# A change to a kernel

A Trainium2 kernel in raw Bass. Each change is traced through the code before it is run; then its result is given, and at the end why.

## The inputs

From the reference program:

~~~python
kernel_name = 'mk_conv_preact_d2_conv_nchw64_r2_a839ab'
~~~

The reference program's inputs, by name, type and shape:

~~~text
x: float32 [32, 32, 56, 56]
L0_conv_weight: float32 [32, 3136, 288]
L0_conv_bias: float32 [32, 3136]
L1_conv_W_emb: float32 [32, 32]
L1_conv_b_emb: float32 [32]
L1_conv_W_att: float32 [64, 1]
L1_conv_b_att: float32 [1]
L1_conv_W_conv: float32 [64, 32]
L1_conv_b_conv: float32 [32]
L1_conv_gamma: float32 [32]
L1_conv_beta: float32 [32]
~~~

## The kernel

This version passes the check below. Parts that the changes do not touch are left out, as marked.

~~~python
from contextlib import ExitStack
import concourse.bass as bass
from concourse import mybir
FP32 = mybir.dt.float32
U32 = mybir.dt.uint32
ALU = mybir.AluOpType
ACT = mybir.ActivationFunctionType
AX = mybir.AxisListType
BATCH, C, H, W = 32, 32, 56, 56
N = H * W
K = 3
IN_DIM = C * K * K
NEIGHBOURS = 16
P = 128
PER = P // C
GROUPS = BATCH // PER
HP, WP = H + 2, W + 2
EPS = 1e-5
CH = 448
NCH = N // CH
QN = N // PER
QH = H // PER
ROWLEN = C + 2
TCOLS = 112
TSTEP = N // TCOLS
def gate(engine, sem, value, passed):
    engine.wait_ge(sem, value)
    engine.sem_inc(passed, 1)
# ... lines 29 to 31 left out
        enter = stack.enter_context
# ... lines 33 to 43 left out
        cleared = enter(nc.semaphore("n0_cleared"))
        chain = enter(nc.semaphore("n0_chain"))
# ... lines 46 to 112 left out
def convolve(nc, weight, xg, conv):
# ... lines 114 to 116 left out
    with ExitStack() as stack:
        enter = stack.enter_context
# ... lines 119 to 122 left out
        ident = enter(nc.sbuf_tensor("ident_c", [P, P], FP32))
        w_ps = enter(nc.psum_tensor("w_ps", [P, 2, 512], FP32))
        conv_ps = enter(nc.psum_tensor("conv_ps", [P, 2, SLOTS, P], FP32))
# ... lines 126 to 130 left out
        turned = enter(nc.semaphore("c_turned"))
# ... lines 132 to 135 left out
        passed = enter(nc.semaphore("c_passed"))
# ... lines 137 to 151 left out
            def body(row, before, j, r, u):
                if u is None:
                    sp.wait_ge(multiplied, row * W + W)
                    for k in range(K):
                        sp.dma_start(windows[k:KC:K, r, :, :],
                                     xg_rows[:, bass.ds(row + k, PER, QH), :]).then_inc(win_loaded[r], 16)
                    return
                sp.wait_ge(turned, before + SLOTS)
                for q in range(PER):
                    at = (row * W + j * (2 * SLOTS) + (u * SLOTS + q * QN)) * IN_DIM
                    sp.dma_start(w_in[C * q:C * (q + 1), u, :, :].rearrange("o s i -> o (s i)"),
                                 weight_rows[:, bass.ds(at, SLOTS * IN_DIM)]).then_inc(w_loaded[u], 16)
# ... lines 164 to 180 left out
            def turn(before, s, u):
                pe.wait_ge(wt_ready, before + (s + 1))
                for k in range(K):
                    last = nc.tensor.transpose(w_ps[0:KC, s % 2, k * P:(k + 1) * P], w_in[:, u, s, k::K], ident[:])
                last.then_inc(turned, 1)
            def body(row, before, j, r, u):
                if u is None:
                    gate(pe, win_loaded[r], (row - r) * (8 * K) + 16 * K, passed)
                    return
                pe.wait_ge(w_loaded[u], (row * CHUNKS + j) * (16 * PER) + 16 * PER)
                turn(before, 0, u)
                pe.wait_ge(copied, (row * CHUNKS + j) * 2 + (u + 1))
                for s in range(SLOTS):
                    if s + 1 < SLOTS:
                        turn(before, s + 1, u)
                    pe.wait_ge(wt_ready, before + (s + 1 + WT_FREE))
                    for k in range(K):
                        x_k = windows[:, r, :, :].rearrange("p q (b w) -> p q b w", w=WP)[:, :, :, bass.ds(j * (2 * SLOTS) + (u * SLOTS + s + k), 1)]
                        last = nc.tensor.matmul(conv_ps[:, u, s, :], w_turned[:, s, k * P:(k + 1) * P], x_k,
                                                start=k == 0, stop=k == K - 1)
                    last.then_inc(multiplied, 1)
# ... lines 202 to 205 left out
            def body(row, before, j, r, u):
                if u is None:
                    return
                for s in range(SLOTS):
                    act.wait_ge(turned, before + (s + 1 + TURN_FREE))
                    act.wait_ge(multiplied, before + (s - SLOTS + 1 + MUL_FREE))
                    nc.scalar.activation(w_turned[:, s, :], w_ps[0:KC, s % 2, 0:K * P], ACT.Copy).then_inc(wt_ready, 1)
# ... lines 213 to 216 left out
            def body(row, before, j, r, u):
                if u is None:
                    return
                dve.wait_ge(multiplied, before + (SLOTS + MUL_FREE))
                for q in range(PER):
                    rows = slice(C * q, C * (q + 1))
                    last = nc.vector.tensor_copy(
                        conv_sb[rows, :, bass.ds(row * W + (j * (2 * SLOTS) + u * SLOTS), SLOTS)],
                        conv_ps[rows, u, :, C * q:C * q + BATCH].rearrange("p s b -> p b s"))
                last.then_inc(copied, 1)
            each_half(dve, body)
def prepare(nc, x, conv, bias, W_emb, W_att, feat, unit, base, half_sq, table):
    conv_rows, base_rows = conv.rearrange("b c n -> (b c) n"), base.rearrange("b c n -> (b c) n")
    x_rows = x.rearrange("b c h w -> (b c) (h w)")
    TBANK = 3
    TBANKS = -(-TSTEP // TBANK)
    TRING = 4
    TW = PER * ROWLEN
    STORES = 2 + 3 * PER
    with ExitStack() as stack:
        enter = stack.enter_context
# ... lines 238 to 253 left out
        table_ps = enter(nc.psum_tensor("table_ps", [P, TRING, 512], FP32))
        const_loaded = enter(nc.semaphore("p_const"))
        cleared = enter(nc.semaphore("p_cleared"))
        shares_made = enter(nc.semaphore("p_shares"))
        const_ready = enter(nc.semaphore("p_ready"))
        chain = enter(nc.semaphore("p_chain"))
        chain_act = enter(nc.semaphore("p_chain_act"))
# ... lines 261 to 359 left out
        def _(act):
            act.wait_ge(const_ready, 1)
            with act.Fori(0, GROUPS // 2) as i:
                for par in range(2):
# ... lines 364 to 369 left out
                    act.wait_ge(half_made, g * NCH + 1)
                    act.wait_ge(feat_ready, g + 1)
                    nc.scalar.activation(squares[:, :], feat_sb[:, par, :], ACT.Square,
                                         accum_out=col(par, sumsq)).then_inc(chain_act, 1)
# ... lines 374 to 376 left out
                    nc.scalar.activation(unit_sb[:, par, :], feat_sb[:, par, :], ACT.Copy,
# ... lines 378 to 384 left out
                    for c0, n in ((0, 4), (4, 3)):
                        act.wait_ge(half_made, g * NCH + (c0 + n + 1))
                        nc.scalar.activation(half_sb[:, c0 * CH:(c0 + n) * CH].rearrange("p (a b) -> p a b", b=CH),
                                             half_ps[0:PER, 0:n, 0:CH], ACT.Copy).then_inc(half_ready, 1)
                    act.sem_clear(chain_act)
        @block.tensor
        def _(pe):
            pe.wait_ge(const_loaded, 16 * (2 * PER + 2))
            nc.tensor.matmul(half_ps[:, 0, 0:2], w_emb_t[:].rearrange("k b c -> k (b c)"), w_att[:], start=True, stop=True).then_inc(shares_made, 1)
            pe.sem_inc(half_made, 1)
            pe.wait_ge(const_ready, 1)
            with pe.Fori(0, GROUPS // 2) as i:
                for par in range(2):
                    g = i * 2 + par
                    pe.wait_ge(feat_ready, g + 1)
                    for t in range(TBANKS):
# ... lines 401 to 404 left out
                        for k in range(t * TBANK, min((t + 1) * TBANK, TSTEP)):
                            at = (k - t * TBANK) * TW
                            last = nc.tensor.matmul(table_ps[0:TCOLS, t % TRING, at:at + TW],
                                                    feat_sb[:, par, k::TSTEP], to_table[:].rearrange("p b c -> p (b c)"),
                                                    start=True, stop=True)
                        last.then_inc(table_made, 1)
                    pe.wait_ge(squares_ready, g + 1)
                    for c in range(NCH):
                        pe.wait_ge(half_ready, g * 2 + (1 if c < 4 else 2))
                        nc.tensor.matmul(half_ps[0:PER, c % 4, 0:CH], halves[:], squares[:, c * CH:(c + 1) * CH],
                                         start=True, stop=True).then_inc(half_made, 1)
        @block.gpsimd
        def _(pool):
            pool.sem_inc(half_ready, 1)
            pool.sem_inc(table_ready, 1)
            pool.wait_ge(cleared, 1)
            nc.gpsimd.affine_select(out=to_table[:, :, 0:C], in_=to_table[:, :, 0:C], compare_op=ALU.not_equal, fill=1.0,
                                    base=0, pattern=[[-C, PER], [-1, C]], channel_multiplier=1).then_inc(cleared, 1)
            with pool.Fori(0, GROUPS // 2) as i:
                for par in range(2):
                    g = i * 2 + par
                    pool.wait_ge(stored[par], (i + 1) * (16 * STORES))
                    pool.dma_start(x1_sb[:, par, :], conv_rows[bass.ds(g * P, P), :]).then_inc(loaded[par], 16)
                    pool.dma_start(x_sb[:, par, :], x_rows[bass.ds(g * P, P), :]).then_inc(loaded[par], 16)
                    pool.wait_ge(feat_ready, g + 1)
                    nc.gpsimd.tensor_tensor(x_sb[:, par, :], x1_sb[:, par, :], feat_sb[:, par, :], ALU.add).then_inc(base_ready, 1)
TILES = PER * N // P
# ... lines 432 to 456 stand in the diff
    NB = len(BANKS)
    LAST = NB * BANK
    KD = C + 2
    F0 = 64
# ... lines 461 to 479 stand in the diff
        total = enter(nc.sbuf_tensor("total", [P, 2], FP32))
        inverse = enter(nc.sbuf_tensor("inverse", [P, 1], FP32))
        attn = enter(nc.sbuf_tensor("attn", [P, NEIGHBOURS], FP32))
        weighted = enter(nc.sbuf_tensor("weighted", [P, NEIGHBOURS, C], FP32))
        summed = enter(nc.sbuf_tensor("summed", [P, 2, C], FP32))
        y_sb = enter(nc.sbuf_tensor("y_sb", [C, 2, N], FP32))
        ident = enter(nc.sbuf_tensor("ident_a", [P, P], FP32))
# ... lines 487 to 490 left out
        att_bias = enter(nc.sbuf_tensor("att_bias", [P, 1], FP32))
        to_y = enter(nc.sbuf_tensor("to_y", [F0 + C, C], FP32))
        ps = enter(nc.psum_tensor("psum", [P, 8 * BANK], FP32))
        cleared = enter(nc.semaphore("a_cleared"))
# ... lines 495 to 498 left out
        ident_ready = enter(nc.semaphore("a_ident"))
        half0_loaded = enter(nc.semaphore("a_half0"))
        half1_loaded = enter(nc.semaphore("a_half1"))
        scored = enter(nc.semaphore("a_scored"))
        scores_in = enter(nc.semaphore("a_scores_in"))
# ... lines 504 to 509 stand in the diff
        pe_passed = enter(nc.semaphore("a_pe_passed"))
        dve_passed = enter(nc.semaphore("a_dve_passed"))
        near0a = enter(nc.semaphore("a_near0a"))
        near0b = enter(nc.semaphore("a_near0b"))
        near1a = enter(nc.semaphore("a_near1a"))
        near1b = enter(nc.semaphore("a_near1b"))
        logits_ready = enter(nc.semaphore("a_logits"))
        exp_ready = enter(nc.semaphore("a_exp"))
        summed_ready = enter(nc.semaphore("a_summed"))
        sums_turned = enter(nc.semaphore("a_turned"))
        sums_in = enter(nc.semaphore("a_sums_in"))
        y_made = enter(nc.semaphore("a_y_made"))
        y_in = enter(nc.semaphore("a_y_in"))
        y_stored0 = enter(nc.semaphore("a_y_stored0"))
        y_stored1 = enter(nc.semaphore("a_y_stored1"))
        chain = enter(nc.semaphore("a_chain"))
# ... lines 526 to 537 stand in the diff
                sp.dma_start(att_own[C:C + 1, :], b_att.rearrange("(k o) -> k o", o=1)).then_inc(const_loaded, 16)
                sp.dma_start(att_other[0:C, :], W_att[C:2 * C, :]).then_inc(const_loaded, 16)
                sp.dma_start(to_y[0:C, :], W_conv[0:C, :]).then_inc(const_loaded, 16)
                sp.dma_start(to_y[C:C + 1, :], b_conv.rearrange("(o k) -> o k", o=1)).then_inc(const_loaded, 16)
                sp.dma_start(to_y[F0:F0 + C, :], W_conv[C:2 * C, :]).then_inc(const_loaded, 16)
            def load_half(g, half):
                sp.wait_ge(y_made, g * YG + (half + 1) * (YG // 2))
                cols = slice(half * 2 * N, (half + 1) * 2 * N)
                at = bass.ds(g * COLS + half * 2 * N, 2 * N)
# ... lines 547 to 583 stand in the diff
        def _(pe):
            pe.sem_inc(y_made, YG)
            pe.sem_inc(scored, STAGE_FREE)
            pe.wait_ge(const_loaded, 16 * 7)
            pe.wait_ge(spread_ready, 1)
            nc.tensor.matmul(ps[:, 0:1], spread[:], att_own[:], start=True, stop=False)
# ... lines 590 to 628 stand in the diff
            act.sem_inc(sums_in, SUMS_FREE)
            act.sem_inc(y_in, Y_FREE)
            for par in range(2):
# ... lines 632 to 668 stand in the diff
        def _(dve):
            dve.sem_inc(scores_free, SCORES_FREE)
            dve.sem_inc(near_free, NEAR_FREE)
            dve.sem_inc(sums_turned, SUMMED_FREE)
# ... lines 673 to 678 stand in the diff
            dve.wait_ge(const_loaded, 16 * 7)
# ... lines 680 to 763 stand in the diff
    out_rows = out.rearrange("b c h w -> (b c) (h w)")
    with ExitStack() as stack:
        enter = stack.enter_context
        y_all = enter(nc.sbuf_tensor("y_all", [P, GROUPS, N], FP32))
        base_sb = enter(nc.sbuf_tensor("base_sb", [P, 4, N], FP32))
        stats = enter(nc.sbuf_tensor("stats_o", [P, GROUPS * NCH, 6], FP32))
# ... lines 770 to 774 left out
        cleared = enter(nc.semaphore("o_cleared"))
        const_loaded = enter(nc.semaphore("o_const"))
        average_ready = enter(nc.semaphore("o_average"))
        chain = enter(nc.semaphore("o_chain"))
# ... lines 779 to 783 left out
        y_loaded = [enter(nc.semaphore(f"o_y{g}")) for g in range(GROUPS)]
        base_loaded = [enter(nc.semaphore(f"o_b{g}")) for g in range(GROUPS)]
        stored = [enter(nc.semaphore(f"o_s{g}")) for g in range(GROUPS)]
# ... lines 787 to 791 left out
        def _(sp):
            for b in range(PER):
                for i, src in enumerate((gamma, beta)):
                    sp.dma_start(affine[C * b:C * (b + 1), i:i + 1], src.rearrange("(c o) -> c o", o=1)).then_inc(const_loaded, 16)
            for g in range(GROUPS):
                sp.dma_start(y_all[:, g, :], y_rows[g * P:(g + 1) * P, :]).then_inc(y_loaded[g], 16)
            for g in range(GROUPS):
# ... lines 799 to 802 left out
        def _(pool):
            nc.gpsimd.memset(average[:], 0.0).then_inc(average_ready, 1)
            for n, d in enumerate(range(1 - PER, PER)):
                pool.wait_ge(average_ready, n + 1)
                nc.gpsimd.affine_select(out=average[:], in_=average[:], compare_op=ALU.not_equal, fill=1.0 / PER,
                                        base=C * d, pattern=[[-1, P]], channel_multiplier=1).then_inc(average_ready, 1)
            for g in range(GROUPS):
                pool.wait_ge(added, g + 1)
                pool.dma_start(out_rows[g * P:(g + 1) * P, :], y_all[:, g, :]).then_inc(stored[g], 16)
            for g in range(GROUPS):
                pool.wait_ge(stored[g], 16)
        @block.vector
        def _(dve):
            steps = [0]
            def link(instruction):
                steps[0] += 1
                instruction.then_inc(chain, 1)
                dve.wait_ge(chain, steps[0])
            link(nc.vector.memset(col(eps), EPS))
            for g in range(GROUPS):
                dve.wait_ge(y_loaded[g], 16)
                for c in range(NCH):
                    nc.vector.bn_stats(stats[:, g * NCH + c, :], y_all[:, g, c * CH:(c + 1) * CH]).then_inc(chain, 1)
                    steps[0] += 1
            dve.wait_ge(chain, steps[0])
            link(nc.vector.bn_aggr(moments[:], stats[:].rearrange("p a b -> p (a b)")))
            dve.sem_inc(cleared, 1)
            dve.wait_ge(averaged, 1)
            link(nc.vector.tensor_copy(col(mean), average_ps[:, 0:1]))
            link(nc.vector.tensor_tensor(col(dev), moments[:, 0:1], col(mean), ALU.subtract))
            link(nc.vector.tensor_tensor(col(second), col(dev), col(dev), ALU.mult))
            link(nc.vector.tensor_tensor(col(second), col(second), moments[:, 1:2], ALU.add))
# ... lines 835 to 863 left out
def build(nc, x, weight, bias, W_emb, b_emb, W_att, b_att, W_conv, b_conv, gamma, beta, out):
    xg = nc.dram_tensor("xg", [C, HP, BATCH, WP], FP32).ap()
    conv, base, y = (nc.dram_tensor(name, [BATCH, C, N], FP32).ap() for name in ("conv", "base", "y"))
    feat, unit = (nc.dram_tensor(name, [C, BATCH * N], FP32).ap() for name in ("feat", "unit"))
    half_sq = nc.dram_tensor("half_sq", [BATCH * N], FP32).ap()
    table = nc.dram_tensor("table", [BATCH * N, ROWLEN], FP32).ap()
# ... lines 870 to 894 left out
~~~

## The check

Each version is built for the chip and then run in the instruction-level simulator with its race detector on. The run must end, and the outputs must be finite and agree with the reference within bounds. A version can fail by a data race, a semaphore race, a deadlock, NaN or inf, wrong values, a read of memory that it has not written, or a refusal by the build. The simulator fills memory that was never written with NaN and refuses most reads of bytes that still belong to an earlier tile.

## Change 1, to the kernel above

~~~diff
--- before.py
+++ after.py
@@ -432,25 +432,39 @@
 HALF_TILES = TILES // 2
 TAIL = N % P
 FULL = N // P
-TURN_LAG = 3
-ATT_LAG = 2
+ROW_LAG = 1
+ATT_LAG = 3
+EXP_LAG = 4
+TURN_LAG = 4
 PEEL = 4
-def each_tile(engine, body, between=None):
-    for half in range(2):
-        first = half * HALF_TILES
-        b = 2 * half
-        for k in range(first, first + PEEL):
-            body(k, k % 2, k // 2, b)
-        if between is not None:
-            between(half)
+def each_tile(engine, body, between):
+    def start(g, half):
+        for k in range(half * HALF_TILES, half * HALF_TILES + PEEL):
+            body(g, k, k % 2, k // 2, 2 * half)
+        between(g, half)
+    def others(g, half):
+        first, b = half * HALF_TILES, 2 * half
         for k0, count, batch in ((first + PEEL, FULL - PEEL, b), (first + FULL, 1, None), (first + FULL + 1, FULL, b + 1)):
             if batch is None:
-                body(k0, k0 % 2, k0 // 2, (b, b + 1))
+                body(g, k0, k0 % 2, k0 // 2, (b, b + 1))
                 continue
             with engine.Fori(0, count // 2) as i:
                 for u in range(2):
                     k = k0 + u
-                    body(i * 2 + k, k % 2, i + k // 2, batch)
+                    body(g, i * 2 + k, k % 2, i + k // 2, batch)
+    def rest(g):
+        others(g, 0)
+        start(g, 1)
+        others(g, 1)
+    start(0, 0)
+    with engine.Fori(0, GROUPS - 1) as g:
+        rest(g)
+        start(g + 1, 0)
+    rest(GROUPS - 1)
+def begun(g, k, lag):
+    return not (isinstance(g, int) and isinstance(k, int) and g * TILES + k < lag)
+def earlier(k, lag):
+    return k - lag + TILES if isinstance(k, int) and k < lag else k - lag
 def attend(nc, feat, unit, half_sq, table, W_emb, b_emb, W_att, b_att, W_conv, b_conv, y):
     BANK = 512
     BANKS = [(c, min(BANK, N - c)) for c in range(0, N, BANK)]
@@ -461,19 +475,34 @@
     LOADS = 4
     COLS = PER * N
     H8 = NEIGHBOURS // 2
+    PART = 224
+    PARTS = N // PART
+    PASSED = NEIGHBOURS
+    FLAG = LAST + BANK - 1
     NEVER = -3.0e38
+    ALL = GROUPS * TILES
+    OWN_LAG = 2
     with ExitStack() as stack:
         enter = stack.enter_context
         queries = enter(nc.sbuf_tensor("queries", [KD, 2, P], FP32))
         points = enter(nc.sbuf_tensor("points", [KD, COLS], FP32))
         hidden = enter(nc.sbuf_tensor("hidden", [F0 + C, COLS], FP32))
         scores = enter(nc.sbuf_tensor("scores", [P, 2, N], FP32))
-        best = enter(nc.sbuf_tensor("best", [P, 2, NEIGHBOURS], FP32))
-        place = enter(nc.sbuf_tensor("place", [P, 2, NEIGHBOURS], U32))
+        found = enter(nc.sbuf_tensor("found", [P, PARTS, H8], FP32))
+        rest = enter(nc.sbuf_tensor("rest", [P, PARTS * H8], FP32))
+        best = enter(nc.sbuf_tensor("best", [P, NEIGHBOURS + 1], FP32))
+        doubt = enter(nc.sbuf_tensor("doubt", [P, 2], FP32))
+        ones = enter(nc.sbuf_tensor("ones", [P, 1], FP32))
+        doubts = enter(nc.sbuf_tensor("doubts", [1, 1], U32))
+        place = enter(nc.sbuf_tensor("place", [P, NEIGHBOURS], U32))
+        placed = enter(nc.sbuf_tensor("placed", [P, NEIGHBOURS], FP32))
+        swap = enter(nc.sbuf_tensor("swap", [P, NEIGHBOURS], FP32))
+        own_place = enter(nc.sbuf_tensor("own_place", [P, TILES], FP32))
+        own_number = enter(nc.sbuf_tensor("own_number", [P, TILES], U32))
         row = enter(nc.sbuf_tensor("row", [P, 2, NEIGHBOURS], U32))
-        first_row = enter(nc.sbuf_tensor("first_row", [P, 6], FP32))
+        batch_row = enter(nc.sbuf_tensor("batch_row", [P, TILES], FP32))
         near = enter(nc.sbuf_tensor("near", [P, 2, NEIGHBOURS, ROWLEN], FP32))
-        share = enter(nc.sbuf_tensor("share", [P, TILES], FP32))
+        own = enter(nc.sbuf_tensor("own", [P, TILES, ROWLEN], FP32))
         logit = enter(nc.sbuf_tensor("logit", [P, 2, 2, NEIGHBOURS], FP32))
         top = enter(nc.sbuf_tensor("top", [P, 1], FP32))
         expd = enter(nc.sbuf_tensor("expd", [P, 2, NEIGHBOURS], FP32))
@@ -504,6 +533,11 @@
         staged0 = enter(nc.semaphore("a_staged0"))
         staged1 = enter(nc.semaphore("a_staged1"))
         scores_free = enter(nc.semaphore("a_scores_free"))
+        doubt_ready = enter(nc.semaphore("a_doubt"))
+        doubts_made = enter(nc.semaphore("a_doubts_made"))
+        doubts_in = enter(nc.semaphore("a_doubts_in"))
+        own_in = enter(nc.semaphore("a_own_in"))
+        numbered = enter(nc.semaphore("a_numbered"))
         rows_ready = enter(nc.semaphore("a_rows_ready"))
         near_free = enter(nc.semaphore("a_near_free"))
         pool_passed = enter(nc.semaphore("a_pool_passed"))
@@ -526,12 +560,12 @@
         block = enter(nc.Block())
         half_loaded, near_in, y_stored = [half0_loaded, half1_loaded], [(near0a, near0b), (near1a, near1b)], [y_stored0, y_stored1]
         staged = [staged0, staged1]
-        STAGE_FREE, SCORES_FREE, BANKS_FREE, NEAR_FREE, SUMMED_FREE, SUMS_FREE, Y_FREE = 2 * NB, 2, NB, 2, 2, 1, 1
+        STAGE_FREE, SCORES_FREE, BANKS_FREE, NEAR_FREE, SUMMED_FREE, SUMS_FREE, Y_FREE = 2 * NB, 2, NB, 2, 2, 4, 1
         YG = PER * NCH
         half_sq_row = half_sq.rearrange("(o n) -> o n", o=1)
         @block.sync
         def _(sp):
-            sp.wait_ge(cleared, 8)
+            sp.wait_ge(cleared, 9)
             with nc.allow_non_contiguous_dma(reason="a few small weights"):
                 sp.dma_start(emb_bias[0:C, :], b_emb.rearrange("(k o) -> k o", o=1)).then_inc(const_loaded, 16)
                 sp.dma_start(att_own[0:C, :], W_att[0:C, :]).then_inc(const_loaded, 16)
@@ -547,37 +581,33 @@
                 sp.dma_start(points[0:C, cols], unit[:, at]).then_inc(half_loaded[half], 16)
                 sp.dma_start(hidden[0:C, cols], feat[:, at]).then_inc(half_loaded[half], 16)
                 sp.dma_start(points[C:C + 1, cols], half_sq_row[:, at]).then_inc(half_loaded[half], 16)
-                with nc.allow_non_contiguous_dma(reason="one number of each table row"):
-                    sp.dma_start(share[:, half * HALF_TILES:(half + 1) * HALF_TILES],
-                                 table[at, C + 1].rearrange("(k p) -> p k", p=P)).then_inc(half_loaded[half], 16)
-            def group(g, last):
-                def body(k, par, pair, batch):
-                    tile = g * TILES + k
-                    sp.wait_ge(scored, tile * NB + (STAGE_FREE - NB))
-                    sp.dma_start(queries[0:C, par, :], unit[:, bass.ds(tile * P, P)]).then_inc(staged[par], 16)
-                    sp.dma_start(queries[C + 1:C + 2, par, :], half_sq_row[:, bass.ds(tile * P, P)]).then_inc(staged[par], 16)
-                def between(half):
-                    if half == 0:
-                        load_half(g, 1)
-                    elif not last:
-                        load_half(g + 1, 0)
-                each_tile(sp, body, between)
+                with nc.allow_non_contiguous_dma(reason="a table row for each partition"):
+                    sp.dma_start(own[:, half * HALF_TILES:(half + 1) * HALF_TILES, :],
+                                 table[at, :].rearrange("(k p) c -> p k c", p=P)).then_inc(half_loaded[half], 16)
+            def body(g, k, par, pair, batch):
+                tile = g * TILES + k
+                sp.wait_ge(scored, tile * NB + (STAGE_FREE - NB))
+                sp.dma_start(queries[0:C, par, :], unit[:, bass.ds(tile * P, P)]).then_inc(staged[par], 16)
+                sp.dma_start(queries[C + 1:C + 2, par, :], half_sq_row[:, bass.ds(tile * P, P)]).then_inc(staged[par], 16)
+            def between(g, half):
+                if half == 0:
+                    load_half(g, 1)
+                elif not isinstance(g, int):
+                    load_half(g + 1, 0)
             load_half(0, 0)
-            with sp.Fori(0, GROUPS - 1) as g:
-                group(g, False)
-            group(GROUPS - 1, True)
+            each_tile(sp, body, between)
         @block.gpsimd
         def _(pool):
-            pool.wait_ge(cleared, 8)
+            nc.gpsimd.iota(own_number[:], [[P, TILES]], base=0, channel_multiplier=1).then_inc(numbered, 1)
+            pool.wait_ge(cleared, 9)
             nc.gpsimd.affine_select(out=ident[:], in_=ident[:], compare_op=ALU.not_equal, fill=1.0, base=0,
                                     pattern=[[-1, P]], channel_multiplier=1).then_inc(ident_ready, 1)
             with pool.Fori(0, GROUPS * TILES // 2) as i:
                 for par in range(2):
                     tile = i * 2 + par
                     pool.wait_ge(near_free, tile + 1)
-                    for j in range(NEIGHBOURS):
-                        if j % H8 == 0:
-                            gate(pool, rows_ready, tile * 2 + (j // H8 + 1), pool_passed)
+                    gate(pool, rows_ready, tile + 1, pool_passed)
+                    for j in range(1, NEIGHBOURS):
                         pool.indirect_dma_start(near[:, par, j, :], None, table[:, :],
                                                 bass.IndirectOffsetOnAxis(ap=row[:, par, j:j + 1], axis=0)).then_inc(near_in[par][j // H8], 16)
         @block.tensor
@@ -590,39 +620,51 @@
             nc.tensor.matmul(ps[:, 0:1], spread[:], att_other[:], start=False, stop=True).then_inc(bias_made, 1)
             pe.wait_ge(const_ready, 1)
             pe.wait_ge(ident_ready, 1)
-            with pe.Fori(0, GROUPS) as g:
-                def turn(k, par):
-                    tile = g * TILES + k
-                    pe.wait_ge(summed_ready, tile + 1)
-                    pe.wait_ge(sums_in, tile + SUMS_FREE)
-                    nc.tensor.transpose(ps[0:C, LAST:LAST + P], summed[:, par, :], ident[:]).then_inc(sums_turned, 1)
-                def convolve_1x1(half):
-                    turned = TILES if half else HALF_TILES + PEEL - TURN_LAG
-                    pe.wait_ge(sums_in, g * TILES + (turned + SUMS_FREE))
-                    for c in range(2 * NCH):
-                        at = half * 2 * N + c * CH
-                        pe.wait_ge(y_in, g * YG + (half * (YG // 2) + c + Y_FREE))
-                        nc.tensor.matmul(ps[0:C, LAST:LAST + CH], to_y[:], hidden[:, at:at + CH],
-                                         start=True, stop=True).then_inc(y_made, 1)
-                    gate(pe, y_in, g * YG + ((half + 1) * (YG // 2) + Y_FREE), pe_passed)
-                def body(k, par, pair, batch):
-                    tile = g * TILES + k
-                    if isinstance(k, int) and k in (0, HALF_TILES):
-                        pe.wait_ge(half_loaded[k // HALF_TILES], g * (16 * LOADS) + 16 * LOADS)
-                    pe.wait_ge(staged[par], (g * (TILES // 2) + pair) * 32 + 32)
-                    parts = [(0, P, batch)] if isinstance(batch, int) else [(0, TAIL, batch[0]), (TAIL, P - TAIL, batch[1])]
-                    for c, (at, width) in enumerate(BANKS):
-                        gate(pe, scores_in, tile * NB + (c + 1), pe_passed)
-                        for r0, rows, b in parts:
-                            last = nc.tensor.matmul(ps[r0:r0 + rows, at:at + width], queries[:, par, r0:r0 + rows],
-                                                    points[:, b * N + at:b * N + at + width], start=True, stop=True)
-                        last.then_inc(scored, 1)
-                    if not isinstance(k, int) or k >= TURN_LAG:
-                        turn(k - TURN_LAG, (par + TURN_LAG) % 2)
-                each_tile(pe, body, lambda half: convolve_1x1(0) if half else None)
-                for k in range(TILES - TURN_LAG, TILES):
-                    turn(k, k % 2)
-                convolve_1x1(1)
+            def add_doubts(tile):
+                gate(pe, doubt_ready, tile + 1, pe_passed)
+                gate(pe, sums_in, tile + (SUMS_FREE - TURN_LAG + 1), pe_passed)
+                for i in range(2):
+                    last = nc.tensor.matmul(ps[0:1, FLAG:FLAG + 1], ones[:], doubt[:, i:i + 1], start=i == 0, stop=i == 1)
+                last.then_inc(doubts_made, 1)
+                gate(pe, doubts_in, tile + 1, pe_passed)
+            def turn(tile, par):
+                pe.wait_ge(summed_ready, tile + 1)
+                pe.wait_ge(sums_in, tile + SUMS_FREE)
+                nc.tensor.transpose(ps[0:C, LAST:LAST + P], summed[:, par, :], ident[:]).then_inc(sums_turned, 1)
+            def convolve_1x1(g, half):
+                pe.wait_ge(sums_in, g * TILES + ((half + 1) * HALF_TILES + SUMS_FREE))
+                for c in range(2 * NCH):
+                    at = half * 2 * N + c * CH
+                    pe.wait_ge(y_in, g * YG + (half * (YG // 2) + c + Y_FREE))
+                    nc.tensor.matmul(ps[0:C, LAST:LAST + CH], to_y[:], hidden[:, at:at + CH],
+                                     start=True, stop=True).then_inc(y_made, 1)
+                gate(pe, y_in, g * YG + ((half + 1) * (YG // 2) + Y_FREE), pe_passed)
+            def body(g, k, par, pair, batch):
+                tile = g * TILES + k
+                if isinstance(k, int) and k in (0, HALF_TILES):
+                    gate(pe, half_loaded[k // HALF_TILES], g * (16 * LOADS) + 16 * LOADS, pe_passed)
+                pe.wait_ge(staged[par], (g * (TILES // 2) + pair) * 32 + 32)
+                parts = [(0, P, batch)] if isinstance(batch, int) else [(0, TAIL, batch[0]), (TAIL, P - TAIL, batch[1])]
+                for c, (at, width) in enumerate(BANKS):
+                    gate(pe, scores_in, tile * NB + (c + 1), pe_passed)
+                    for r0, rows, b in parts:
+                        last = nc.tensor.matmul(ps[r0:r0 + rows, at:at + width], queries[:, par, r0:r0 + rows],
+                                                points[:, b * N + at:b * N + at + width], start=True, stop=True)
+                    last.then_inc(scored, 1)
+                if begun(g, k, 1):
+                    add_doubts(tile - 1)
+                if begun(g, k, TURN_LAG):
+                    turn(tile - TURN_LAG, (par + TURN_LAG) % 2)
+            def between(g, half):
+                if half:
+                    convolve_1x1(g, 0)
+                elif not isinstance(g, int):
+                    convolve_1x1(g - 1, 1)
+            each_tile(pe, body, between)
+            add_doubts(ALL - 1)
+            for tile in range(ALL - TURN_LAG, ALL):
+                turn(tile, tile % 2)
+            convolve_1x1(GROUPS - 1, 1)
         @block.scalar
         def _(act):
             act.sem_inc(scores_in, BANKS_FREE)
@@ -632,37 +674,58 @@
                 act.sem_inc(y_stored[par], 16)
             act.wait_ge(bias_made, 1)
             nc.scalar.activation(att_bias[:], ps[:, 0:1], ACT.Copy).then_inc(const_ready, 1)
-            with act.Fori(0, GROUPS) as g:
-                def finish(k, par):
-                    tile = g * TILES + k
-                    act.wait_ge(logits_ready, tile + 1)
-                    nc.scalar.activation(expd[:, par, :], logit[:, par, 1, :], ACT.Exp,
-                                         accum_out=total[:, par:par + 1]).then_inc(exp_ready, 1)
-                    act.wait_ge(sums_turned, tile + (1 + SUMMED_FREE))
-                    nc.scalar.activation(hidden[F0:F0 + C, bass.ds(k * P, P)], ps[0:C, LAST:LAST + P],
-                                         ACT.Copy).then_inc(sums_in, 1)
-                def store_y(half):
-                    for b in range(2):
-                        act.wait_ge(y_stored[b], g * 32 + (half + 1) * 16)
-                        for c in range(NCH):
-                            made = half * (YG // 2) + b * NCH + c + 1
-                            act.wait_ge(y_made, g * YG + (made + YG))
-                            nc.scalar.activation(y_sb[:, b, c * CH:(c + 1) * CH], ps[0:C, LAST:LAST + CH], ACT.Copy).then_inc(y_in, 1)
-                        act.wait_ge(y_in, g * YG + (made + Y_FREE))
-                        act.dma_start(y[bass.ds(g * PER + (2 * half + b), 1), :, :].rearrange("o c n -> (o c) n"),
-                                      y_sb[:, b, :]).then_inc(y_stored[b], 16)
-                def body(k, par, pair, batch):
-                    tile = g * TILES + k
-                    act.wait_ge(scores_free, tile + (SCORES_FREE - 1))
-                    for c, (at, width) in enumerate(BANKS):
-                        act.wait_ge(scored, tile * NB + (c + 1 + STAGE_FREE))
-                        nc.scalar.activation(scores[:, par, at:at + width], ps[:, at:at + width], ACT.Copy).then_inc(scores_in, 1)
-                    if not isinstance(k, int) or k >= TURN_LAG:
-                        finish(k - TURN_LAG, (par + TURN_LAG) % 2)
-                each_tile(act, body, lambda half: store_y(0) if half else None)
-                for k in range(TILES - TURN_LAG, TILES):
-                    finish(k, k % 2)
-                store_y(1)
+            def copy_doubts(tile):
+                act.wait_ge(doubts_made, tile + 1)
+                nc.scalar.activation(doubts[:], ps[0:1, FLAG:FLAG + 1], ACT.Copy).then_inc(doubts_in, 1)
+            def copy_own(tile, k, par):
+                act.wait_ge(near_free, tile + 1)
+                nc.scalar.activation(near[:, par, 0:1, :], own[:, bass.ds(k, 1), :], ACT.Copy).then_inc(own_in, 1)
+            def exponentiate(tile, par):
+                act.wait_ge(logits_ready, tile + 1)
+                nc.scalar.activation(expd[:, par, :], logit[:, par, 1, :], ACT.Exp,
+                                     accum_out=total[:, par:par + 1]).then_inc(exp_ready, 1)
+            def finish(tile, k):
+                act.wait_ge(sums_turned, tile + (1 + SUMMED_FREE))
+                nc.scalar.activation(hidden[F0:F0 + C, bass.ds(k * P, P)], ps[0:C, LAST:LAST + P],
+                                     ACT.Copy).then_inc(sums_in, 1)
+            def store_y(g, half):
+                for b in range(2):
+                    act.wait_ge(y_stored[b], g * 32 + (half + 1) * 16)
+                    for c in range(NCH):
+                        made = half * (YG // 2) + b * NCH + c + 1
+                        act.wait_ge(y_made, g * YG + (made + YG))
+                        nc.scalar.activation(y_sb[:, b, c * CH:(c + 1) * CH], ps[0:C, LAST:LAST + CH], ACT.Copy).then_inc(y_in, 1)
+                    act.wait_ge(y_in, g * YG + (made + Y_FREE))
+                    act.dma_start(y[bass.ds(g * PER + (2 * half + b), 1), :, :].rearrange("o c n -> (o c) n"),
+                                  y_sb[:, b, :]).then_inc(y_stored[b], 16)
+            def body(g, k, par, pair, batch):
+                tile = g * TILES + k
+                if begun(g, k, EXP_LAG):
+                    exponentiate(tile - EXP_LAG, (par + EXP_LAG) % 2)
+                act.wait_ge(scores_free, tile + (SCORES_FREE - 1))
+                for c, (at, width) in enumerate(BANKS):
+                    act.wait_ge(scored, tile * NB + (c + 1 + STAGE_FREE))
+                    nc.scalar.activation(scores[:, par, at:at + width], ps[:, at:at + width], ACT.Copy).then_inc(scores_in, 1)
+                if begun(g, k, 1):
+                    copy_doubts(tile - 1)
+                if begun(g, k, TURN_LAG):
+                    finish(tile - TURN_LAG, earlier(k, TURN_LAG))
+                if begun(g, k, OWN_LAG):
+                    copy_own(tile - OWN_LAG, earlier(k, OWN_LAG), par)
+            def between(g, half):
+                if half:
+                    store_y(g, 0)
+                elif not isinstance(g, int):
+                    store_y(g - 1, 1)
+            each_tile(act, body, between)
+            for lag in range(TURN_LAG, 0, -1):
+                exponentiate(ALL - lag, lag % 2)
+                if lag == TURN_LAG:
+                    copy_doubts(ALL - 1)
+                finish(ALL - lag, TILES - lag)
+                if lag > OWN_LAG:
+                    copy_own(ALL - (lag - OWN_LAG), TILES - (lag - OWN_LAG), lag % 2)
+            store_y(GROUPS - 1, 1)
             for b in range(2):
                 act.wait_ge(y_stored[b], 16 + 32 * GROUPS)
         @block.vector
@@ -673,6 +736,7 @@
             for t, value in ((ident, 0.0), (emb_bias, 1.0), (att_own, 0.0), (att_other, 0.0), (to_y, 0.0)):
                 nc.vector.memset(t[:], value).then_inc(cleared, 1)
             nc.vector.memset(spread[:], 1.0).then_inc(chain, 1)
+            nc.vector.memset(ones[:], 1.0).then_inc(cleared, 1)
             nc.vector.memset(queries[C:C + 2, :, :], -1.0).then_inc(cleared, 1)
             nc.vector.memset(points[C:C + 2, :], -1.0).then_inc(cleared, 1)
             nc.vector.memset(hidden[C:F0, :], 1.0).then_inc(cleared, 1)
@@ -680,84 +744,163 @@
             dve.wait_ge(chain, 1)
             nc.vector.tensor_scalar(spread[:], spread[:], emb_bias[:, 0:1], None, ALU.mult).then_inc(spread_ready, 1)
             dve.sem_clear(chain)
-            columns = [(0, 0), (0, 1), (1, 1), (2, 2), (2, 3), (3, 3)]
-            for i, (low, high) in enumerate(columns):
-                nc.vector.memset(first_row[0:TAIL, i:i + 1], float(low * N)).then_inc(chain, 1)
-                nc.vector.memset(first_row[TAIL:P, i:i + 1], float(high * N)).then_inc(chain, 1)
-            dve.wait_ge(chain, 2 * len(columns))
+            for k0, k1, rows, b in ((0, FULL + 1, slice(0, P), 0), (FULL, FULL + 1, slice(TAIL, P), 1),
+                                    (FULL + 1, HALF_TILES, slice(0, P), 1)):
+                for half in range(2):
+                    at = half * HALF_TILES
+                    if rows.start:
+                        dve.wait_ge(chain, 2)
+                    nc.vector.memset(batch_row[rows, at + k0:at + k1], float((2 * half + b) * N)).then_inc(chain, 1)
+            dve.wait_ge(numbered, 1)
+            dve.wait_ge(chain, 6)
+            nc.vector.tensor_tensor(own_place[:], own_number[:], batch_row[:], ALU.subtract).then_inc(chain, 1)
+            dve.wait_ge(chain, 7)
             dve.sem_clear(chain)
             dve.wait_ge(const_ready, 1)
-            with dve.Fori(0, GROUPS) as g:
-                steps = [0]
-                def step(instruction):
-                    instruction.then_inc(chain, 1)
-                    steps[0] += 1
-                    return steps[0]
-                def logits(k, par, pair):
-                    tile = g * TILES + k
-                    for part in near_in[par]:
-                        dve.wait_ge(part, (g * (TILES // 2) + pair + 1) * (16 * H8))
-                    raw, shifted = logit[:, par, 0, :], logit[:, par, 1, :]
-                    n = step(nc.vector.tensor_scalar(raw, near[:, par, :, C], share[:, bass.ds(k, 1)], att_bias[:, 0:1],
-                                                      ALU.add, ALU.add))
-                    dve.wait_ge(chain, n)
-                    n = step(nc.vector.scalar_tensor_tensor(raw, raw, 0.1, raw, ALU.mult, ALU.max))
-                    dve.wait_ge(chain, n)
-                    n = step(nc.vector.reduce_max(top[:], raw, AX.X))
-                    dve.wait_ge(chain, n)
-                    nc.vector.tensor_scalar(shifted, raw, top[:, 0:1], None, ALU.subtract).then_inc(logits_ready, 1)
-                def sums(k, par):
-                    tile = g * TILES + k
-                    dve.wait_ge(exp_ready, tile + 1)
-                    n = step(nc.vector.reciprocal(inverse[:], total[:, par:par + 1]))
-                    dve.wait_ge(chain, n)
-                    n = step(nc.vector.tensor_scalar(attn[:], expd[:, par, :], inverse[:, 0:1], None, ALU.mult))
-                    dve.wait_ge(chain, n)
-                    n = step(nc.vector.tensor_tensor(weighted[:], near[:, par, :, 0:C],
-                                                     attn[:].rearrange("p (k o) -> p k o", o=1).to_broadcast([P, NEIGHBOURS, C]), ALU.mult))
-                    dve.wait_ge(chain, n)
-                    dve.sem_inc(near_free, 1)
-                    dve.wait_ge(sums_turned, tile + (SUMMED_FREE - 1))
-                    nc.vector.tensor_reduce(summed[:, par, :], weighted[:].rearrange("p k c -> p c k"), AX.X, ALU.add).then_inc(summed_ready, 1)
-                def clear_chain():
-                    dve.wait_ge(chain, steps[0])
-                    dve.sem_clear(chain)
-                    steps[0] = 0
-                def body(k, par, pair, batch):
-                    tile = g * TILES + k
-                    lagged = not isinstance(k, int) or k >= ATT_LAG
-                    column = columns.index((batch, batch) if isinstance(batch, int) else batch)
-                    s = scores[:, par, :]
-                    gate(dve, scores_in, tile * NB + (NB + BANKS_FREE), dve_passed)
-                    n = step(nc.vector.max(best[:, par, 0:H8], s))
-                    if lagged:
-                        logits(k - ATT_LAG, par, pair - 1)
-                    dve.wait_ge(chain, n)
-                    n = step(nc.vector.max_index(place[:, par, 0:H8], best[:, par, 0:H8], s))
-                    dve.wait_ge(chain, n)
-                    nc.vector.tensor_scalar(row[:, par, 0:H8], place[:, par, 0:H8], first_row[:, column:column + 1], None,
-                                            ALU.add).then_inc(rows_ready, 1)
-                    if lagged:
-                        sums(k - ATT_LAG, par)
-                    n = step(nc.vector.match_replace(s, best[:, par, 0:H8], s, NEVER))
-                    dve.wait_ge(chain, n)
-                    n = step(nc.vector.max(best[:, par, H8:], s))
-                    dve.wait_ge(chain, n)
-                    n = step(nc.vector.max_index(place[:, par, H8:], best[:, par, H8:], s))
-                    dve.wait_ge(chain, n)
-                    dve.sem_inc(scores_free, 1)
-                    nc.vector.tensor_scalar(row[:, par, H8:], place[:, par, H8:], first_row[:, column:column + 1], None,
-                                            ALU.add).then_inc(rows_ready, 1)
+            steps = [0]
+            def step(instruction):
+                instruction.then_inc(chain, 1)
+                steps[0] += 1
+                return steps[0]
+            def clear_chain():
+                dve.wait_ge(chain, steps[0])
+                dve.sem_clear(chain)
+                steps[0] = 0
+            def rows_placed():
+                return step(nc.vector.tensor_copy(placed[:], place[:]))
+            def rows_distance(n):
+                dve.wait_ge(chain, n)
+                return step(nc.vector.tensor_scalar(swap[:], placed[:], -1.0, placed[:, 0:1], ALU.mult, ALU.add))
+            def rows_swap(n, k):
+                dve.wait_ge(chain, n)
+                return step(nc.vector.scalar_tensor_tensor(swap[:], placed[:], own_place[:, bass.ds(k, 1)], swap[:],
+                                                           ALU.is_equal, ALU.mult))
+            def rows_out(n, k, par):
+                dve.wait_ge(chain, n)
+                nc.vector.scalar_tensor_tensor(row[:, par, :], placed[:], batch_row[:, bass.ds(k, 1)], swap[:],
+                                               ALU.add, ALU.add).then_inc(rows_ready, 1)
+            def await_near(par, pair):
+                for part, count in zip(near_in[par], (H8 - 1, H8)):
+                    gate(dve, part, pair * (16 * count) + 16 * count, dve_passed)
+            def logits_raw(tile, k, par):
+                dve.wait_ge(own_in, tile + 1)
+                return step(nc.vector.tensor_scalar(logit[:, par, 0, :], near[:, par, :, C], own[:, bass.ds(k, 1), C + 1],
+                                                    att_bias[:, 0:1], ALU.add, ALU.add))
+            def logits_leaky(n, par):
+                raw = logit[:, par, 0, :]
+                dve.wait_ge(chain, n)
+                return step(nc.vector.scalar_tensor_tensor(raw, raw, 0.1, raw, ALU.mult, ALU.max))
+            def logits_top(n, par):
+                dve.wait_ge(chain, n)
+                return step(nc.vector.reduce_max(top[:], logit[:, par, 0, :], AX.X))
+            def logits_out(n, par):
+                dve.wait_ge(chain, n)
+                nc.vector.tensor_scalar(logit[:, par, 1, :], logit[:, par, 0, :], top[:, 0:1], None,
+                                        ALU.subtract).then_inc(logits_ready, 1)
+            def sums_inverse(tile, par):
+                dve.wait_ge(exp_ready, tile + 1)
+                return step(nc.vector.reciprocal(inverse[:], total[:, par:par + 1]))
+            def sums_attention(n, par):
+                dve.wait_ge(chain, n)
+                return step(nc.vector.tensor_scalar(attn[:], expd[:, par, :], inverse[:, 0:1], None, ALU.mult))
+            def sums_weighted(n, par):
+                dve.wait_ge(chain, n)
+                return step(nc.vector.tensor_tensor(weighted[:], near[:, par, :, 0:C],
+                                                    attn[:].rearrange("p (k o) -> p k o", o=1).to_broadcast([P, NEIGHBOURS, C]), ALU.mult))
+            def sums_out(n, tile, par):
+                dve.wait_ge(chain, n)
+                dve.sem_inc(near_free, 1)
+                dve.wait_ge(sums_turned, tile + (SUMMED_FREE - 1))
+                nc.vector.tensor_reduce(summed[:, par, :], weighted[:].rearrange("p k c -> p c k"), AX.X, ALU.add).then_inc(summed_ready, 1)
+            def body(g, k, par, pair, batch):
+                tile = g * TILES + k
+                rows_due, attention_due = begun(g, k, ROW_LAG), begun(g, k, ATT_LAG)
+                row_k, att_k, other = earlier(k, ROW_LAG), earlier(k, ATT_LAG), 1 - par
+                att_tile = tile - ATT_LAG
+                s = scores[:, par, :]
+                def search(*parts):
+                    for c in parts:
+                        n = step(nc.vector.max(found[:, c, :], s[:, c * PART:(c + 1) * PART]))
+                    return n
+                gate(dve, scores_in, tile * NB + (NB + BANKS_FREE), dve_passed)
+                search(0)
+                if rows_due:
+                    n = rows_placed()
+                search(1)
+                if rows_due:
+                    n = rows_distance(n)
+                search(2)
+                if rows_due:
+                    n = rows_swap(n, row_k)
+                search(3)
+                if attention_due:
+                    await_near(other, g * (TILES // 2) + pair - 2 + par)
+                if rows_due:
+                    rows_out(n, row_k, other)
+                search(4)
+                if attention_due:
+                    n = logits_raw(att_tile, att_k, other)
+                search(5)
+                if attention_due:
+                    n = logits_leaky(n, other)
+                search(6)
+                if attention_due:
+                    n = logits_top(n, other)
+                search(7)
+                if attention_due:
+                    logits_out(n, other)
+                search(8, 9, 10)
+                if attention_due:
+                    n = sums_inverse(att_tile, other)
+                search(11)
+                if attention_due:
+                    n = sums_attention(n, other)
+                all_found = search(12, 13)
+                if attention_due:
+                    n = sums_weighted(n, other)
+                found_all = found[:].rearrange("p a b -> p (a b)")
+                dve.wait_ge(chain, all_found)
+                eight = step(nc.vector.max(best[:, 0:H8], found_all))
+                if attention_due:
+                    sums_out(n, att_tile, other)
+                dve.wait_ge(chain, eight)
+                n = step(nc.vector.match_replace(rest[:], best[:, 0:H8], found_all, NEVER))
+                step(nc.vector.reduce_max(best[:, PASSED:PASSED + 1], found[:, :, H8 - 1], AX.X))
+                dve.wait_ge(chain, n)
+                n = step(nc.vector.max(best[:, H8:NEIGHBOURS], rest[:]))
+                dve.wait_ge(chain, n)
+                nc.vector.tensor_tensor(doubt[:], best[:, H8::H8], best[:, H8 - 1:NEIGHBOURS:H8], ALU.is_ge).then_inc(doubt_ready, 1)
+                step(nc.vector.max_index(place[:, 0:H8], best[:, 0:H8], s))
+                before = steps[0]
+                gate(dve, doubts_in, tile + 1, dve_passed)
+                in_doubt = dve.value_load(doubts[0:1, 0:1], min_val=0, max_val=2 * P)
+                dve.wait_ge(chain, before)
+                with dve.If(in_doubt > 0):
+                    nc.vector.match_replace(s, best[:, 0:H8], s, NEVER).then_inc(chain, 1)
+                    dve.wait_ge(chain, before + 1)
+                    nc.vector.max(best[:, H8:NEIGHBOURS], s).then_inc(chain, 1)
+                    dve.wait_ge(chain, before + 2)
+                    nc.vector.max_index(place[:, H8:], best[:, H8:NEIGHBOURS], s).then_inc(chain, 1)
+                with dve.Else():
+                    nc.vector.max_index(place[:, H8:], best[:, H8:NEIGHBOURS], s).then_inc(chain, 3)
+                steps[0] += 3
+                dve.wait_ge(chain, steps[0])
+                dve.sem_inc(scores_free, 1)
+                clear_chain()
+                if isinstance(k, int) and k == 0 and not isinstance(g, int):
+                    dve.wait_ge(rows_ready, g * TILES)
+                    step(nc.vector.tensor_scalar(batch_row[:], batch_row[:], float(PER * N), None, ALU.add))
                     clear_chain()
-                each_tile(dve, body)
-                for k in range(TILES - ATT_LAG, TILES):
-                    logits(k, k % 2, k // 2)
-                    sums(k, k % 2)
-                dve.wait_ge(chain, steps[0])
-                dve.wait_ge(rows_ready, g * (2 * TILES) + 2 * TILES)
-                nc.vector.tensor_scalar(first_row[:], first_row[:], float(PER * N), None, ALU.add).then_inc(chain, 1)
-                steps[0] += 1
-                clear_chain()
+            each_tile(dve, body, lambda g, half: None)
+            n = rows_swap(rows_distance(rows_placed()), TILES - 1)
+            for tile in range(ALL - ATT_LAG, ALL):
+                k, par = tile - ALL + TILES, tile % 2
+                await_near(par, tile // 2)
+                if tile == ALL - ATT_LAG:
+                    rows_out(n, TILES - 1, 1)
+                logits_out(logits_top(logits_leaky(logits_raw(tile, k, par), par), par), par)
+                n = sums_attention(sums_inverse(tile, par), par)
+                sums_out(sums_weighted(n, par), tile, par)
 def normalise_output(nc, y, base, gamma, beta, out):
     y_rows = y.rearrange("b c n -> (b c) n")
     base_rows = base.rearrange("b c n -> (b c) n")
~~~

### Trace

1. The diff, hunk by hunk.
   - Lags and `each_tile`: lags are now ROW 1, ATT 3, EXP 4, TURN 4. The pipeline runs across groups, with new `begun` and `earlier`.
   - SBUF: adds found, rest, doubt, ones, doubts, placed/swap, own_place, own_number, batch_row and own. `best` loses its parity dimension and gains a 17th column. share and first_row go.
   - Semaphores: doubt_ready, doubts_made, doubts_in, own_in and numbered are added. SUMS_FREE is 4 and `cleared` is waited to 9.
   - SP: loads `own` instead of `share`.
   - Pool: adds an iota, one rows_ready per tile, and gathers only j=1..15.
   - PE: adds `add_doubts` into ps[0, FLAG], and lagged turns.
   - ACT: adds copy_doubts and copy_own, and splits exponentiate from finish.
   - DVE: 14-part search, own swap, If/Else on the doubt, and a batch_row bump.

2. Constants: N=3136, TILES=98, HALF_TILES=49, TAIL=64, FULL=24, NB=7, LAST=3584, FLAG=4095, YG=28, ALL=784. A group visits k 0..3, 4..23, 24, 25..48, 49..52, 53..72, 73, 74..97. Tile 24 starts at 3072, so 64 rows belong to the first batch. 98 is even, so k%2 is the tile's parity. `begun` is false only for tiles below the lag in `start(0, 0)`. `earlier(0, 4)` gives 94. A symbolic k is at least 4, so k-4 never goes negative.

3. Start-up counts. The `cleared` memsets are 5 + ones + queries + points + hidden = 9, matching both waits. `ones` reaches PE through `const_loaded`, which SP feeds only after 9. The batch_row memsets give chain 6. The partial one on rows 64..127 waits for 2, which are the two memsets it overlaps. own_place is p+128k minus the batch start, and Pool's iota is awaited by `dve.wait_ge(numbered, 1)`.

4. Space: points and hidden take 50176 B each, scores and y_sb 25088 each, own 13328, near 4352, and the rest about 8 KiB. That is near 176 KB, against about 208 KiB.

5. Does reloading `own`, points or hidden overtake a reader? `load_half(g+1, 0)` waits y_made (g+1)*28+14, reached when convolve(g,0) is done. That convolve waits `sums_in` g*98+49+4. With 4 preloaded, this means finish(48) is done. ACT issued copy_own(48) at k=50, before finish(48) at k=52, and DVE's logits for 48 precede its sum. Half 1 is reloaded after convolve(g,1) at the next group's k=3, when turn(97) has run. Closed by the sums_in wait.

6. Bank 7. The Trainium skill's PSUM page calls any overlap of two engines in one bank and quadrant an error, even at disjoint columns. FLAG shares the bank with LAST..LAST+447. `add_doubts(t-1)` waits sums_in ≥ t, so finish(t-5) has been read out; that is the last turn PE issued. `gate(pe, doubts_in, ...)` then holds the next turn until ACT has read the flag. convolve ends with a gate on y_in. The start flag clears bits of the bank, but nothing else in it is accumulating, and the second matmul adds to a set bit. For the tail's `add_doubts(783)`, sums_in ≥ 784 = 4+780, so finish(779) is done, and 779 was the last turn. Closed.

7. Deadlock at a middle tile t. DVE body t needs exp(t-3), which ACT issues first in body t+1. ACT body t needs doubts(t-1), turn(t-4) and near_free for t-4, all fed by DVE body t-1. DVE then needs doubts_in t+1, from PE body t+1 after scoring t+1. That scoring needs banks drained of tile t, and the staged queries of tile t+1, which SP loads once tile t-1 is scored. ACT's copy of scores t+1 needs scores_free t+2, which is body t-1. Then copy_doubts(t) follows. sums_out(t-3) needs turn(t-5), from PE body t-1. No cycle.

8. Group edges. After k=52, PE convolves, ACT stores, and SP waits for y_made before staging 53; none of them needs query 53 for this. At k=0, half 0 has already been requested after k=52. After k=3, PE convolves the previous half 1 and SP loads half 1. No cycle.

9. Tail. ACT: exp 780, doubts 783, finish 780, own 782 (parity 0); then exp 781, finish 781, own 783, whose near_free 784 comes from DVE's weighted(781), which only needs exp 781. DVE waits near 781 first, whose rows came in body 782. It then writes the rows of 783, and Pool gathers them after near_free 784. turn(783) needs the sum of 783, which needs turn(781). It drains.

10. Near counts. await_near takes g*49+pair-2+par. At t=3 (pair 1, par 1) this is pair 0 of parity 0, tile 0. At t=4 it is pair 0 of parity 1, tile 1. Counts are 7 and 8 gathers, matching j 1..7 and 8..15. Row slot reuse: rows_out(t-1) follows await_near(t-3), the same slot. near column 0 is written by ACT after near_free and read after `own_in`.

11. Selection. Each part's top 8 gives 112 candidates. best[:, 8::8] is columns 8 and 16; best[:, 7:16:8] is 7 and 15. The first comparison catches a tie across the eighth; the second catches a part whose eighth reaches the sixteenth best. Either sends all rows to the old search, which is right for every row. Otherwise max_index on the untouched scores is valid. reduce_max into column 16 is covered, because the count waited for right before the comparison is higher than its own.

12. The swap. swap = (placed == own) * (placed[0] - placed), so own's slot receives the first place and slot 0 is replaced by own's row. The set of sixteen is unchanged, and softmax and sum do not depend on order.

13. batch_row bump: after body k=0 of group g, rows_ready ≥ g*98 means the rows of the last tile are made. It runs seven times, and the last group uses the seventh. The largest value is 31*3136, exact in fp32.

14. Chain. Both branches add 3, the wait follows, then the clear, so every body starts at 0. `placed`, `top` and `weighted` have unchained last readers, but later chained DVE instructions are waited on before rewriting, and the skill's PSUM page calls the Vector queue strict FIFO. `doubts` is rewritten only after doubt_ready of the next tile, which DVE issues after value_load.

15. `then_inc(chain, 3)` on a compute instruction: the skill's overview lists compute increments of 1. Whether the builder refuses 3 is not shown. The same holds for registers taken by value_load in 36 unrolled bodies. Both remain open, with no printed line making either fail.

16. Weighing: no data, semaphore or ordering fault was found. The riskiest access is the flag column in bank 7, closed by the gates on sums_in and doubts_in. The remaining doubt is a build refusal over step 15. The forecast is a pass.

Verdict before the run: it passes the check (chance of passing: 80 in 100).

### Result

The version passed the check.

## Why change 1 passed

A near version failed with a data race:

~~~text
RaceCondition: Single-core race (core 0)
WRITE(batch_row) without proper synchronization with prior op WRITE(batch_row) which is DVE instruction #1083, but this WRITE is only synchronized with DVE instructions through #1082.
Prior Instruction I-6732 : DVE Memset out=[dt.float32@batch_row_set+49:[[98, 128], [1, 25]]] mode=Const constant=1170472960  update:S[a_chain]++1
Current Instruction I-6736 : DVE Memset wait:S[a_chain]>=1 out=[dt.float32@batch_row_set+6345:[[98, 64], [1, 1]]] mode=Const constant=1175650304  update:S[a_chain]++1
~~~

From that version to this one:

~~~diff
--- before.py
+++ after.py
@@ -749,5 +749,6 @@
                 for half in range(2):
                     at = half * HALF_TILES
-                    dve.wait_ge(chain, 1) if rows.start else None
+                    if rows.start:
+                        dve.wait_ge(chain, 2)
                     nc.vector.memset(batch_row[rows, at + k0:at + k1], float((2 * half + b) * N)).then_inc(chain, 1)
             dve.wait_ge(numbered, 1)
~~~

The easy place to break is the start-up fill of `batch_row`. The first tuple writes all partitions: columns 0 to 24 for half 0, then 49 to 73 for half 1, each with `.then_inc(chain, 1)`. The second tuple rewrites partitions 64 to 127 of columns 24 and 73. `chain` was cleared just before, so half 1's full memset is the second increment. `dve.wait_ge(chain, 2)` makes both partial memsets wait until both full ones have completed. No third increment can come before the first partial memset, since the later ones stand behind it on the same engine.

The near version waited for 1. Its message names the pair: the prior memset `batch_row_set+49`, 25 columns, constant 1170472960 (6272.0, or 2\*3136), and the current memset at `+6345`, which is 64\*98+73, constant 1175650304 (9408.0, or 3\*3136). The current one carries `wait:S[a_chain]>=1` and is synchronized only through #1082, while the prior write is #1083. That is half 1's partial memset over half 1's full one.

The deciding rule comes from the message: a DVE write that overlaps an earlier DVE write must be ordered after it by a wait or an explicit drain; issue order does not count. The later `dve.wait_ge(chain, 6)` covers the readers of the table, not this overwrite.

The trace in hindsight. The forecast was right. Step 3 decided it: it found the wait of 2 on the partial memset. One phrase there is false: "The partial one on rows 64..127 waits for 2, which are the two memsets it overlaps". There are two partial memsets; each overlaps one full memset, column 24 for half 0 and column 73 for half 1. The wait of 2 is what half 1's needs, while half 0's alone would need 1.

Step 12's "The set of sixteen is unchanged" rests on each point being among its own sixteen, which the step did not test; the values agreed on the inputs run. The result settles step 15 for this builder: `then_inc(chain, 3)` and the `value_load` calls were accepted and the run ended. It settles nothing about them on a chip (not run).

To carry over. When setup code fills a table and then overwrites part of it on the same engine, number the increments in loop order and check that each overwrite waits for the count of the exact write it overlaps, for every pass of the inner loop.
